# A change to a kernel

A Trainium2 kernel in Tile for eight cores. Each change is traced through the code before it is run; then its result is given, and at the end why.

## The inputs

From the reference program:

~~~python
kernel_name = 'mk_seq_preln_d2_jaxref_r8_1abd85'
~~~

The reference program's inputs, by name, type and shape, before any split over the cores:

~~~text
L0_attn_z: bfloat16 [2, 1024, 128]
L0_attn_wq: bfloat16 [128, 64]
L0_attn_wk: bfloat16 [128, 64]
L0_attn_wv: bfloat16 [128, 64]
L0_attn_fcq_w: bfloat16 [64, 1024]
L0_attn_fcq_b: bfloat16 [1024]
L0_attn_fck_w: bfloat16 [64, 1024]
L0_attn_fck_b: bfloat16 [1024]
L0_attn_fcv_w: bfloat16 [64, 1024]
L0_attn_fcv_b: bfloat16 [1024]
L0_attn_fco_w: bfloat16 [1024, 128]
L0_attn_fco_b: bfloat16 [128]
L0_ffn_router_w: bfloat16 [8, 128]
L0_ffn_up_proj: bfloat16 [8, 128, 256]
L0_ffn_down_proj: bfloat16 [8, 128, 128]
L1_attn_W_kv_down: bfloat16 [128, 128]
L1_attn_W_k_up: bfloat16 [128, 128]
L1_attn_W_v_up: bfloat16 [128, 128]
L1_attn_W_q: bfloat16 [128, 128]
L1_attn_W_q_rope: bfloat16 [128, 32]
L1_attn_W_k_rope: bfloat16 [128, 32]
L1_attn_W_o: bfloat16 [128, 128]
L1_ffn_Wr1: bfloat16 [128, 32]
L1_ffn_br1: bfloat16 [32]
L1_ffn_Wr2: bfloat16 [32, 8]
L1_ffn_br2: bfloat16 [8]
L1_ffn_Ws1: bfloat16 [128, 512]
L1_ffn_bs1: bfloat16 [512]
L1_ffn_Ws2: bfloat16 [512, 128]
L1_ffn_bs2: bfloat16 [128]
L1_ffn_We1: bfloat16 [8, 128, 512]
L1_ffn_be1: bfloat16 [8, 512]
L1_ffn_We2: bfloat16 [8, 512, 128]
L1_ffn_be2: bfloat16 [8, 128]
~~~

## The kernel

This version passes the check below. Parts that the changes do not touch are left out, as marked.

~~~python
import math
import ml_dtypes
import numpy as np
import concourse.bass as bass
import concourse.tile as tile
from concourse import mybir
F32 = mybir.dt.float32
BF = mybir.dt.bfloat16
U32 = mybir.dt.uint32
AF = mybir.ActivationFunctionType
ALU = mybir.AluOpType
AX = mybir.AxisListType
EPS = 1e-5
GROUP = [list(range(8))]
LO, HI = 1e-25, 1e25
def input_shard_spec():
    return {"L0_attn_z": ("core_a", None, None)}
def _tables():
    tab = np.zeros((4, 128, 544), np.float32)
    inv = 1.0 / 10000.0 ** (np.arange(0, 32, 2, dtype=np.float32) / 32)
    p = np.arange(128)
    for c in range(4):
# ... lines 23 to 27 left out
        key = 4 * (p % 32) + p // 32
        qry = 4 * np.arange(32) + c
        tab[c, :, 512:544] = np.where(key[:, None] <= qry[None, :], 0.0, -1e30)
    const = np.zeros((128, 128 + 8), np.float32)
    const[:, :128] = np.eye(128)
    const[:, 128:136] = np.arange(8)
    bfc = np.zeros((64, 1024), np.float32)
    rows = np.arange(64)
    m8 = (rows[:, None] // 8 == np.arange(8)[None, :]).astype(np.float32)
    bfc[:64, 0:1024] = np.repeat(m8, 128, axis=1)
    idn = np.zeros((128, 128 + 1024), np.float32)
    idn[:, :128] = np.eye(128)
    idn[:8, 128:] = np.repeat(np.eye(8), 128, axis=1)
    k = np.arange(512)
    ktok = 4 * (32 * (k // 128) + k % 32) + k % 128 // 32
    nat = np.where(ktok[None, None, :] <= (4 * p[None, :] + np.arange(4)[:, None])[:, :, None], 0.0, -1e30)
    return tab, const, bfc.astype(ml_dtypes.bfloat16), idn.astype(ml_dtypes.bfloat16), nat.astype(ml_dtypes.bfloat16)
def kernel(tc: tile.TileContext, ins: dict, outs: list) -> None:
# ... lines 46 to 61 left out
    ):
        def mtile(dt=F32, name="m"):
            return P.tile([128, 512 if dt == F32 else 1024], dt, name=name, tag="m", bufs=2)
        def stile(name="s"):
            return P.tile([128, 2, 512], F32, name=name, tag="S", bufs=2)
        def atile(name="acc"):
            return P.tile([128, 512], F32, name=name, tag="A", bufs=2)
        def load(name, shape, src, eng, dt=BF):
            t = W.tile(shape, dt, name=name)
            eng.dma_start(out=t[:], in_=src)
            return t
# ... lines 73 to 79 left out
        rows = W.tile([16, 128], BF, name="rows")
# ... lines 81 to 89 left out
        rhs1 = W.tile([128, 352], BF, name="rhs1")
# ... lines 91 to 98 left out
        qw = W.tile([128, 224], BF, name="qw")
# ... lines 100 to 103 left out
        tab = W.tile([128, 544], F32, name="tab")
# ... lines 105 to 108 left out
        wr2b = W.tile([33, 8], BF, name="wr2b")
# ... lines 110 to 113 left out
        we1 = W.tile([128, 9, 512], BF, name="we1")
        we2 = W.tile([128, 9, 4, 128], BF, name="we2")
        b2 = W.tile([128, 128], BF, name="b2")
        idb = idn[:]
        hm8 = bfc[:].rearrange("p (h q) -> p h q", h=8)
        idf = const[:, 0:128]
        iota8 = const[:, 128:136]
        E = {}
        safe = False
        mhalf = W.tile([128, 8], F32, name="mhalf")
        zva = W.tile([128, 8, 65], BF, name="zva")
        fcvT = W.tile([128, 8, 128], BF, name="fcvT")
        xo = W.tile([128, 2, 128], BF, name="xo")
        st = W.tile([128, 10, 6], F32, name="st")
        mv = W.tile([128, 10, 2], F32, name="mv")
        rstd = W.tile([128, 10], F32, name="rstd")
        zn = W.tile([128, 10, 128], BF, name="zn")
        zT = W.tile([128, 10, 128], BF, name="zT")
        wT = W.tile([64, 2, 128], BF, name="wT")
        keff = W.tile([128, 8, 128], BF, name="keff")
        qeff = W.tile([128, 8, 128], BF, name="qeff")
        bT = W.tile([128, 16], BF, name="bT")
        MX = [qeff, keff]
        qh = [W.tile([128, 8, 128], BF, name=f"qh{i}") for i in range(2)]
        Q2 = [W.tile([128, 16, 128], BF, name=f"q2_{i}") for i in range(2)]
        one = W.tile([128, 1], F32, name="one")
        def root(sl):
            n = sl.stop - sl.start
            nc.vector.tensor_scalar(out=rstd[:, sl], in0=mv[:, sl, 1], scalar1=EPS, scalar2=None, op0=ALU.add)
            return gp.tensor_tensor(out=rstd[:, sl], in0=rstd[:, sl], in1=mhalf[:, 0:n], op=ALU.pow)
        def stats(sl, src):
            for s in range(sl.start, sl.stop):
                nc.vector.bn_stats(out=st[:, s, :], in_=src(s))
        def aggr(sl):
            for s in range(sl.start, sl.stop):
                nc.vector.bn_aggr(out=mv[:, s, :], in_=st[:, s, :])
        def norm(sl, src):
            for s in range(sl.start, sl.stop):
                nc.vector.tensor_scalar(out=zn[:, s, :], in0=src(s), scalar1=mv[:, s, 0:1], scalar2=rstd[:, s:s + 1],
                                        op0=ALU.subtract, op1=ALU.mult)
        def own(s):
            return xo[:, s, :]
        def tok(s):
            return xa[:, s - 2, :]
        def qh_half(i, a, copy):
            ps = mtile()
            nc.tensor.matmul(ps[:], lhsT=rows[0:8, :], rhs=sel8[:, 512 * a:512 * a + 512], start=True, stop=False, skip_group_check=True)
            for k in range(4):
                nc.tensor.matmul(ps[:, 128 * k:128 * k + 128], lhsT=qeff[:, 4 * a + k, :], rhs=zT[:, i, :], start=False, stop=True,
                                 skip_group_check=True)
            copy(qh[i][:, 4 * a:4 * a + 4, :].rearrange("p j q -> p (j q)"), ps[:])
        def q2_half(i, a, copy):
            pe, po = mtile(), mtile()
            for k in range(4):
                j = 4 * a + k
                for o, p_ in ((0, pe), (64, po)):
                    nc.tensor.matmul(p_[:, 128 * k:128 * k + 128], lhsT=keff[o:o + 64, j, :], rhs=qh[i][o:o + 64, j, :],
                                     start=True, stop=True)
            dst = Q2[i][:, 8 * a:8 * a + 8, :].rearrange("p (j o) q -> p o j q", o=2)
            copy(dst[:, 0], pe[:].rearrange("p (j q) -> p j q", j=4))
            nc.vector.tensor_copy(dst[:, 1], po[:].rearrange("p (j q) -> p j q", j=4))
        def qk0(i, g, t):
            s_ = stile()
            for b in range(2):
                nc.tensor.matmul(s_[:, b, :], lhsT=zT[:, 2 + t, :],
                                 rhs=Q2[i][:, 8 * g + 4 * b:8 * g + 4 * b + 4, :].rearrange("p h q -> p (h q)"),
                                 start=True, stop=not safe)
                if safe:
                    nc.tensor.matmul(s_[:, b, :], lhsT=E["neg1"],
                                     rhs=MX[g][0:16, 4 * b:4 * b + 4, :].rearrange("p h q -> p (h q)"), start=False, stop=True)
            return s_
        def block_max(mxn):
            mxb = wt("mxb", [128, 16], BF)
            nc.vector.tensor_copy(mxb[:], mxn[:])
            ps = mtile(BF)
            nc.tensor.transpose(ps[0:16, 0:128], mxb[:], idb)
            mxT = xa[0:16, 1, :]
            nc.vector.tensor_copy(mxT, ps[0:16, 0:128])
            for g in range(2):
                nc.vector.tensor_tensor(out=MX[g][0:16, :, :], in0=idb[0:16, 8 * g:8 * g + 8].unsqueeze(2).to_broadcast([16, 8, 128]),
                                        in1=mxT.unsqueeze(1).to_broadcast([16, 8, 128]), op=ALU.mult)
        def max0(i):
            mxn = wt("mxn", [128, 16])
            for h in range(16):
                s_ = stile()
                for b in range(2):
                    nc.tensor.matmul(s_[:, b, :], lhsT=Q2[i][:, h, :], rhs=zT[:, 2 + 4 * b:6 + 4 * b, :].rearrange("p t k -> p (t k)"),
                                     start=True, stop=True)
                nc.vector.tensor_reduce(out=mxn[:, h:h + 1], in_=s_[:].rearrange("p b c -> p (b c)"), op=ALU.max, axis=AX.X)
            block_max(mxn)
        def max1(i, parts):
            mxn = wt("mxn", [128, 16])
            n = len(parts)
            for h in range(16):
                s_ = stile()
                for b, (kt, diag, _) in enumerate(parts):
# ... lines 210 to 212 left out
                    if diag:
                        nc.tensor.matmul(s_[:, b, :], lhsT=idb, rhs=wrm[:], start=False, stop=True)
                nc.vector.tensor_reduce(out=mxn[:, h:h + 1], in_=s_[:, 0:n, :].rearrange("p b c -> p (b c)"), op=ALU.max, axis=AX.X)
            block_max(mxn)
        wrm = W.tile([128, 512], BF, name="wrm")
        def busy(n):
            ps = atile()
            for _ in range(n):
                nc.tensor.matmul(ps[:], lhsT=wrm[:, 0:128], rhs=wrm[:], start=True, stop=True)
        ET = mybir.EngineType
        with tc.manual_schedule(engines={ET.PE, ET.Activation, ET.DVE, ET.Pool}):
# ... lines 224 to 256 left out
            ps = P.tile([128, 1024], BF, name="ztp", tag="A", bufs=2)
# ... lines 258 to 264 left out
            ps = P.tile([128, 1024], BF, name="ztp", tag="A", bufs=2)
# ... lines 266 to 274 left out
        def values():
            ps = mtile()
            for s in range(8):
                nc.tensor.matmul(ps[:, 64 * s:64 * s + 64], lhsT=zT[:, 2 + s, :], rhs=wv[:], start=True, stop=True)
            nc.vector.tensor_copy(zva[:, :, 0:64], ps[:].rearrange("p (s c) -> p s c", s=8))
        PT = [W.tile([128, 4, 16, 128], BF, name=f"ptd{i}") for i in range(2)]
        PTF = PT[0]
        VA = [W.tile([128, 4, 16, 9], BF, name=f"va{i}") for i in range(2)]
        h1T = [W.tile([33, 128], F32, name=f"h1T{i}") for i in range(2)]
        snd = [W.tile([128, 384], BF, name=f"snd{i}") for i in range(2)]
        gwb = [W.tile([128, 128], BF, name=f"gwb{i}") for i in range(2)]
        gw = [W.tile([128, 8], F32, name=f"gw{i}") for i in range(2)]
        for i in range(2):
            E[f"qb{i}"] = W.tile([128, 16, 128], BF, name=f"qb{i}")
        def late_consts():
# ... lines 290 to 300 left out
            for e in range(9):
                gp.tensor_tensor(out=we1[:, e, :], in0=we1[:, e, :], in1=wb[:, e, :], op=ALU.subtract)
            sy.dma_start(out=we1[0:1, 0:8, :], in_=ins["L1_ffn_be1"].rearrange("(o e) i -> o e i", o=1))
            sy.dma_start(out=we1[0:1, 8, :], in_=ins["L1_ffn_bs1"][:].rearrange("(o i) -> o i", o=1))
            for t in range(1, 4):
                gp.memset(PT[1][:, t, :, 0:32 * t], 0.0)
        def pool_consts():
            gp.memset(fcvT[:], 0.0)
            gp.memset(b2[:], 0.0)
            for i in range(2):
# ... lines 311 to 313 left out
                gp.memset(h1T[i][32:33, :], 1.0)
                gp.memset(gwb[i][:], 0.0)
                gp.memset(gwb[i][:, 8:9], 1.0)
                gp.memset(wt(f"xnd{i}", [128, 128])[:, 0:1], 1.0)
            for t in range(1, 4):
                gp.memset(PT[0][:, t, :, 0:32 * t], 0.0)
        def late_prep():
            for w in (rhs1, qw):
                gp.tensor_copy(w[:, 160:192], w[:, 64:96])
                gp.tensor_scalar(out=w[:, 192:208], in0=w[:, 80:96], scalar1=-1.0, scalar2=None, op0=ALU.mult)
                gp.tensor_copy(w[:, 208:224], w[:, 64:80])
            xb = W.tile([128, 2, 128], F32, name="xb")
            gp.tensor_tensor(out=xb[:], in0=xo[:], in1=fcob[:].unsqueeze(1).to_broadcast([128, 2, 128]), op=ALU.add)
            wr1f = W.tile([128, 32], F32, name="wr1f")
            wr2f = W.tile([33, 8], F32, name="wr2f")
            mskb = W.tile([128, 32], BF, name="mskb")
            E["wr1f"], E["wr2f"], E["mskb"] = wr1f, wr2f, mskb
            gp.tensor_tensor(out=wr1f[:], in0=wr1b[:], in1=wr1c[:], op=ALU.subtract)
            gp.tensor_copy(wr1f[0:1, :], br1b[:])
            gp.tensor_copy(wr2f[:], wr2b[:])
# ... lines 334 to 338 left out
            wkdT = W.tile([128, 128], BF, name="wkdT")
            rw0T = W.tile([128, 8], F32, name="rw0T")
# ... lines 341 to 351 left out
            U = W.tile([128, 8, 128], BF, name="U")
# ... lines 353 to 355 left out
                for k in range(4):
                    j = 4 * g + k
                    nc.tensor.matmul(ps[:, 128 * k:128 * k + 128], lhsT=fcvT[:, j, :], rhs=fco[:, j, :], start=True, stop=True)
                nc.vector.tensor_copy(U[:, 4 * g:4 * g + 4, :].rearrange("p j c -> p (j c)"), ps[:])
                yield
            ps = mtile()
            for j in range(8):
                nc.tensor.matmul(ps[:, 0:128], lhsT=bT[:, 8 + j:9 + j].to_broadcast([128, 128]), rhs=fco[:, j, :], start=(j == 0), stop=(j == 7))
            xres = W.tile([128, 2, 128], F32, name="xres")
            E["xres"] = xres
            nc.vector.tensor_tensor(out=xres[:], in0=xb[:], in1=ps[:, 0:128].unsqueeze(1).to_broadcast([128, 2, 128]), op=ALU.add)
            yield
            ps = mtile()
            nc.tensor.matmul(ps[:, 0:352], lhsT=wkdT[:], rhs=rhs1[:], start=True, stop=True)
            kvw = W.tile([128, 352], BF, name="kvw")
            E["kvw"] = kvw
            nc.vector.tensor_copy(kvw[:], ps[:, 0:352])
            yield
        rec = W.tile([128, 2, 32], F32, name="rec")
        def wt(name, shape, dt=F32):
            if name not in E:
                E[name] = W.tile(shape, dt, name=name)
            return E[name]
        def exp0(s_, t):
            pt = K.tile([128, 8, 128], BF, name="pt", tag="pt", bufs=7)
            nc.scalar.activation(pt[:].rearrange("p h q -> p (h q)"), s_[:].rearrange("p b c -> p (b c)"), AF.Exp, scale=0.125)
            return pt
        def av0(i, g, t, pt, acc):
            for h in range(8):
                a, k = acc[h // 4], h % 4
                nc.tensor.matmul(a[:, 65 * k:65 * k + 65], lhsT=pt[:, h, :], rhs=zva[:, t, :],
                                 start=(t == 0 and k == 0), stop=(t == 7), skip_group_check=True)
        def end0(i, g, acc):
            ctxT = wt(f"ctxT{i}", [128, 8, 128], BF)
            cn = K.tile([128, 8, 64], BF, name="cn")
            for b in range(2):
                av = acc[b][:, 0:260].rearrange("p (h d) -> p h d", d=65)
                rc = rec[:, i, 8 * g + 4 * b:8 * g + 4 * b + 4]
                nc.vector.reciprocal(rc, av[:, :, 64])
                nc.vector.tensor_tensor(out=cn[:, 4 * b:4 * b + 4, :], in0=av[:, :, 0:64], in1=rc.unsqueeze(2).to_broadcast([128, 4, 64]), op=ALU.mult)
            yield
            tp = mtile(BF)
            for k in range(4):
                nc.tensor.transpose(tp[:, 128 * k:128 * k + 128], cn[:, 2 * k:2 * k + 2, :].rearrange("p h d -> p (h d)"), idb)
            nc.vector.tensor_copy(ctxT[:, 4 * g:4 * g + 4, :].rearrange("p j q -> p (j q)"), tp[:, 0:512])
            yield
            yield
        def layernorm(x, key, ptile):
            s6 = wt("s6" + key, [128, 6])
            m2 = wt("m2" + key, [128, 2])
            rs = wt("rs" + key, [128, 1])
            rs2 = wt("rs2" + key, [128, 1])
            xn = wt("xn" + key, [128, 128])
            nc.vector.bn_stats(out=s6[:], in_=x)
            nc.vector.bn_aggr(out=m2[:], in_=s6[:])
            nc.vector.tensor_scalar(out=rs[:], in0=m2[:, 1:2], scalar1=EPS, scalar2=None, op0=ALU.add)
            nc.gpsimd.tensor_tensor(out=rs2[:], in0=rs[:], in1=mhalf[:, 0:1], op=ALU.pow)
            lo = 1 if key[0] == "d" else 0
            nc.vector.tensor_scalar(out=xn[:, lo:128], in0=x[:, lo:128], scalar1=m2[:, 0:1], scalar2=rs2[:], op0=ALU.subtract, op1=ALU.mult)
            yield
            ps = ptile()
            nc.tensor.transpose(ps[:, 0:128], xn[:], idf)
            return ps
        def gates(key, ix, x, sc, g1):
            ixf = wt("ixf" + key, [128, 2])
            t = wt("t" + key, [128, 1])
            w2 = wt("w2" + key, [128, 2])
            g2 = wt("g2" + key, [128, 8])
            nc.scalar.activation(t[:], x[:], AF.Tanh, scale=sc)
            nc.vector.tensor_copy(ixf[:], ix[:, 0:2])
            nc.vector.tensor_scalar(out=w2[:, 0:1], in0=t[:], scalar1=1.0, scalar2=0.25, op0=ALU.add, op1=ALU.mult)
            nc.vector.tensor_scalar(out=w2[:, 1:2], in0=t[:], scalar1=-0.25, scalar2=0.25, op0=ALU.mult, op1=ALU.add)
            nc.vector.tensor_scalar(out=g1[:], in0=iota8, scalar1=ixf[:, 0:1], scalar2=w2[:, 0:1], op0=ALU.is_equal, op1=ALU.mult)
            nc.vector.tensor_scalar(out=g2[:], in0=iota8, scalar1=ixf[:, 1:2], scalar2=w2[:, 1:2], op0=ALU.is_equal, op1=ALU.mult)
            nc.vector.tensor_tensor(out=g1[:], in0=g1[:], in1=g2[:], op=ALU.add)
        def moe0(i):
            key = f"a{i}"
            ctxT = E[f"ctxT{i}"]
            ps = mtile()
            for j in range(8):
                nc.tensor.matmul(ps[:, 0:128], lhsT=ctxT[:, j, :], rhs=E["U"][:, j, :], start=(j == 0), stop=(j == 7))
            x1 = wt(f"x1_{i}", [128, 128])
            nc.vector.tensor_tensor(out=x1[:], in0=ps[:, 0:128], in1=E["xres"][:, i, :], op=ALU.add)
            ps = yield from layernorm(x1[:], key, mtile)
            xT = wt("xT" + key, [128, 128], BF)
            xTf = wt("xTf" + key, [128, 128])
            nc.vector.tensor_copy(xT[:], ps[:, 0:128])
            nc.vector.tensor_copy(xTf[:], ps[:, 0:128])
            yield
            lg = wt("lg" + key, [128, 8])
            mx = wt("mx" + key, [128, 8])
            ix = wt("ix" + key, [128, 8], U32)
            dd = wt("dd" + key, [128, 1])
            g1 = wt("g1" + key, [128, 8])
            def upmm(s_, g, off):
                for k in range(4):
                    nc.tensor.matmul(s_[:, 128 * k:128 * k + 128], lhsT=upw[:, 4 * g + k, off:off + 128], rhs=xT[:], start=True, stop=True)
            def silu(g, sg, su):
                th = wt(f"th{g}", [128, 512], BF)
                nc.scalar.activation(th[:], sg[:], AF.Tanh, scale=0.5)
                us = su
                if i == 1:
                    us = wt(f"us{g}", [128, 512], BF)
                    nc.scalar.copy(us[:], su[:])
                return th, us
            def product(g, th, sg, us):
                u = wt(f"u{g}", [128, 512], BF)
                nc.vector.scalar_tensor_tensor(out=u[:], in0=th[:], scalar=1.0, in1=sg[:], op0=ALU.add, op1=ALU.mult)
                hid = wt(f"hid{g}", [128, 512], BF)
                nc.vector.tensor_tensor(out=hid[:], in0=u[:], in1=us[:], op=ALU.mult)
                return hid
            ps = mtile()
            nc.tensor.matmul(ps[:, 0:8], lhsT=xTf[:], rhs=E["rw0T"][:], start=True, stop=True)
            nc.vector.tensor_copy(lg[:], ps[:, 0:8])
            sg = mtile()
            upmm(sg, 0, 0)
            yield
            su = mtile()
            upmm(su, 0, 128)
            th, us = silu(0, sg, su)
            nc.vector.max(out=mx[:], in_=lg[:])
            nc.vector.max_index(out=ix[:], in_max=mx[:], in_values=lg[:])
            nc.vector.tensor_tensor(out=dd[:], in0=mx[:, 0:1], in1=mx[:, 1:2], op=ALU.subtract)
            yield
            hids = [product(0, th, sg, us)]
            if i == 0:
                yield
                yield
            sg = mtile()
            upmm(sg, 1, 0)
            yield
            su = mtile()
            upmm(su, 1, 128)
            th, us = silu(1, sg, su)
            gates(key, ix, dd, 0.5, g1)
            yield
            hids.append(product(1, th, sg, us))
            yield
            if i == 0:
                yield
                yield
            x2 = wt(f"x2_{i}", [128, 128])
            x2b = wt(f"x2b_{i}", [128, 128])
            for g in range(2):
                ps = mtile()
                for k in range(4):
                    nc.tensor.matmul(ps[:, 128 * k:128 * k + 128], lhsT=hids[g][:, 128 * k:128 * k + 128],
                                     rhs=dnw[:, 4 * g + k, :], start=True, stop=True)
                for k in range(4):
                    ei = 4 * g + k
                    pk = ps[:, 128 * k:128 * k + 128]
                    if ei == 1:
                        nc.vector.tensor_scalar(out=x2b[:], in0=pk, scalar1=g1[:, 1:2], scalar2=None, op0=ALU.mult)
                        continue
                    dst = x2b if ei % 2 else x2
                    nc.vector.scalar_tensor_tensor(out=dst[:], in0=pk, scalar=g1[:, ei:ei + 1],
                                                   in1=(x1 if ei == 0 else dst)[:], op0=ALU.mult, op1=ALU.add)
                yield
            nc.vector.tensor_tensor(out=x2[:], in0=x2[:], in1=x2b[:], op=ALU.add)
        def qkv1(i):
            key = f"b{i}"
            ps = yield from layernorm(E[f"x2_{i}"][:], key, mtile)
            sd = snd[i]
            nc.vector.tensor_copy(sd[:, 256:384], ps[:, 0:128])
            xT = sd[:, 256:384]
            yield
            kvw = E["kvw"]
            pk, pq = mtile(), mtile()
            for p_, w in ((pk, kvw), (pq, qw)):
                nc.tensor.matmul(p_[0:96, 0:128], lhsT=w[:, 0:96], rhs=xT, start=True, stop=True)
                nc.tensor.matmul(p_[0:96, 128:256], lhsT=w[:, 96:192], rhs=xT, start=True, stop=True)
                nc.tensor.matmul(p_[64:96, 256:384], lhsT=w[:, 192:224], rhs=xT, start=True, stop=True)
            cs = tab[64:96, 128 * i:128 * i + 128]
            sn = tab[64:96, 256 + 128 * i:256 + 128 * i + 128]
            t1 = wt("t1" + key, [128, 2, 128])
            t2 = wt("t2" + key, [128, 2, 128])
            qn = wt("qn" + key, [64, 2, 128], BF)
            if i == 1:
                nc.scalar.copy(sd[0:64, 0:256], pk[0:64, 0:256])
            else:
                nc.vector.tensor_copy(sd[0:64, 0:256], pk[0:64, 0:256])
            for a, p_ in ((0, pk), (1, pq)):
                if a == 1:
                    (nc.scalar.copy if i == 1 else nc.vector.tensor_copy)(qn[:].rearrange("p a q -> p (a q)"), pq[0:64, 0:256])
                nc.vector.tensor_tensor(out=t1[64:96, a, :], in0=p_[64:96, 0:128], in1=cs, op=ALU.mult)
                nc.vector.tensor_tensor(out=t2[64:96, a, :], in0=p_[64:96, 256:384], in1=sn, op=ALU.mult)
                if a == 0:
                    nc.vector.tensor_tensor(out=sd[64:96, 0:256].rearrange("p (a q) -> p a q", a=2),
                                            in0=t1[64:96, 0:1, :].to_broadcast([32, 2, 128]),
                                            in1=t2[64:96, 0:1, :].to_broadcast([32, 2, 128]), op=ALU.add)
            ev = wt(f"ev{i}", [128, 8, 384], BF)
            with tc.collective(replica_groups=GROUP, shared_outs=[ev[:]], sems=1) as cc:
                cc.remote_dma_broadcast_einops(ev[:], sd[:], remote_sem=cc.sems[0], repeat="R p f -> S p R f")
                cc.wait_inc(cc.sems[0], 16, acquire=[ev[:]])
            Qb = wt(f"qb{i}", [128, 16, 128], BF)
            qr = wt("qr" + key, [128, 128], BF)
            nc.vector.tensor_tensor(out=qr[64:96], in0=t1[64:96, 1, :], in1=t2[64:96, 1, :], op=ALU.add)
            for a in range(2):
                nc.vector.tensor_tensor(out=Qb[0:64, 8 * a:8 * a + 8, :], in0=hm8,
                                        in1=qn[:, a:a + 1, :].to_broadcast([64, 8, 128]), op=ALU.mult)
                E[f"qdone{i}"] = nc.vector.tensor_copy(Qb[64:96, 8 * a:8 * a + 8, :], qr[64:96].unsqueeze(1).to_broadcast([32, 8, 128]))
            yield
        def recv1(i):
            kvw = E["kvw"]
            kg = wt(f"kg{i}", [128, 12, 128], BF)
            nc.vector.tensor_copy(kg[:].rearrange("p f (c r) -> p f c r", c=4),
                                  E[f"ev{i}"][:, bass.ds(bidx * 4, 4), :].rearrange("p c (f r) -> p f c r", r=32))
            ps = atile() if i == 0 else mtile()
            yield
            for t in range(4):
                nc.tensor.matmul(ps[:, 128 * t:128 * t + 128], lhsT=kg[:, 8 + t, :], rhs=kvw[:, 224:352], start=True, stop=True)
            E[f"va{i}"] = (nc.scalar.copy if i == 0 else nc.vector.tensor_copy)(VA[i][:, :, :, 0:8], ps[:].rearrange("p (t h d) -> p t h d", t=4, h=16))
            yield
        SC = 1.0 / math.sqrt(40.0)
        def chunks1(diag):
            for t in range(4):
                lo = 32 * t if diag else 0
                if 128 - lo > 64:
                    yield t, lo, 0, 8
                    yield t, lo, 8, 16
                else:
                    yield t, lo, 0, 16
# ... lines 578 to 594 left out
        def exp1(s_, PTt, t, lo, h0, h1):
            n = 128 - lo
            nh = (h1 - h0) // 2
            nc.scalar.activation(PTt[:, t, h0:h1, lo:128].rearrange("p (b h) q -> p b h q", b=2),
                                 s_[:, :, 0:nh * n].rearrange("p b (h q) -> p b h q", h=nh), AF.Exp, scale=SC)
        def av1(acc, PTt, V, t, h0, h1, first, last):
            for h in range(h0, h1):
                nc.tensor.matmul(acc[:, 9 * h:9 * h + 9], lhsT=PTt[:, t, h, :], rhs=V[:, t, h, :],
                                 start=(first and h == 0), stop=last, skip_group_check=True)
        def end1(i, acc):
            key = f"c{i}"
            av = acc[:, 0:144].rearrange("p (h d) -> p h d", d=9)
            rc = rec[:, i, 16:32]
            nc.vector.reciprocal(rc, av[:, :, 8])
            an = wt("an" + key, [128, 16, 8], BF)
            nc.vector.tensor_tensor(out=an[:], in0=av[:, :, 0:8], in1=rc.unsqueeze(2).to_broadcast([128, 16, 8]), op=ALU.mult)
            yield
            tp = acc[:, 256:320].bitcast(BF)
            nc.tensor.transpose(tp, an[:].rearrange("p h d -> p (h d)"), idb)
            aT = wt("aT" + key, [128, 128], BF)
            nc.vector.tensor_copy(aT[:], tp)
            yield
            nc.tensor.matmul(acc[:, 384:512], lhsT=aT[:], rhs=wo[:], start=True, stop=True)
            x3 = wt(f"x3_{i}", [128, 128])
            nc.vector.tensor_tensor(out=x3[:], in0=acc[:, 384:512], in1=E[f"x2_{i}"][:], op=ALU.add)
        def attn1(i, parts):
            seq = [(kt, dg, PTt) + c for kt, dg, PTt in parts for c in chunks1(dg)]
            if safe:
                max1(i, parts)
            acc = atile()
            n = len(seq)
            ss = {}
            def qk(k):
                if k < n:
                    kt, dg, PTt, t, lo, h0, h1 = seq[k]
                    ss[k] = qk1(i, kt, dg, t, lo, h0, h1)
            qk(0)
            qk(1)
            tl = seq[-1][3]
            def av(k):
                kt, dg, PTt, t, lo, h0, h1 = seq[k]
                av1(acc, PTt, VA[kt], t, h0, h1, k == 0, kt == parts[-1][0] and t == tl)
            for k in range(n):
                kt, dg, PTt, t, lo, h0, h1 = seq[k]
                exp1(ss.pop(k), PTt, t, lo, h0, h1)
                if k:
                    av(k - 1)
                qk(k + 2)
                yield
            av(n - 1)
            yield
            yield from end1(i, acc)
        def router1(i):
            key = f"d{i}"
            xT = wt("xT" + key, [128, 128], BF)
            ps = yield from layernorm(E[f"x3_{i}"][:], key, mtile)
            xTf = wt("xTf" + key, [128, 128])
            nc.vector.tensor_copy(xT[:], ps[:, 0:128])
            nc.vector.tensor_copy(xTf[:], ps[:, 0:128])
            yield
            ps = mtile()
            nc.tensor.matmul(ps[0:32, 0:128], lhsT=E["wr1f"][:], rhs=xTf[:], start=True, stop=True)
            nc.vector.tensor_scalar(out=h1T[i][0:32, :], in0=ps[0:32, 0:128], scalar1=0.0, scalar2=None, op0=ALU.max)
            yield
            nc.tensor.matmul(ps[:, 128:136], lhsT=h1T[i][:], rhs=E["wr2f"][:], start=True, stop=True)
            lg = wt("lg" + key, [128, 8])
            mx = wt("mx" + key, [128, 8])
            ix = wt("ix" + key, [128, 8], U32)
            tt = wt("tt" + key, [128, 8])
            ee = wt("ee" + key, [128, 2, 8])
            sm = wt("sm" + key, [128, 1])
            pd = wt("pd" + key, [128, 1])
            g1 = wt("g1" + key, [128, 8])
            nc.vector.tensor_copy(lg[:], ps[:, 128:136])
            nc.vector.max(out=mx[:], in_=lg[:])
            nc.vector.tensor_scalar(out=tt[:], in0=mx[:], scalar1=mx[:, 0:1], scalar2=None, op0=ALU.subtract)
            nc.scalar.activation(tt[:], tt[:], AF.Tanh, scale=0.5)
            nc.vector.max_index(out=ix[:], in_max=mx[:], in_values=lg[:])
            yield
            nc.vector.tensor_scalar(out=ee[:, 0, :], in0=tt[:], scalar1=1.0, scalar2=None, op0=ALU.add)
            nc.vector.tensor_scalar(out=ee[:, 1, :], in0=tt[:], scalar1=-1.0, scalar2=1.0, op0=ALU.mult, op1=ALU.add)
            nc.vector.reciprocal(ee[:, 1, :], ee[:, 1, :])
            nc.vector.tensor_tensor(out=ee[:, 0, :], in0=ee[:, 0, :], in1=ee[:, 1, :], op=ALU.mult)
            nc.vector.tensor_reduce(out=sm[:], in_=ee[:, 0, :], op=ALU.add, axis=AX.X)
            nc.vector.reciprocal(sm[:], sm[:])
            nc.vector.scalar_tensor_tensor(out=pd[:], in0=ee[:, 0, 0:1], scalar=ee[:, 0, 1:2], in1=sm[:], op0=ALU.subtract, op1=ALU.mult)
            gates(key, ix, pd, 0.25, g1)
            nc.vector.tensor_scalar(out=gw[i][:, 0:8], in0=g1[:], scalar1=2.0, scalar2=None, op0=ALU.mult)
            nc.vector.tensor_scalar(out=gwb[i][:, 0:8], in0=g1[:], scalar1=2.0, scalar2=None, op0=ALU.mult)
            yield
            ptr = ps[:, 256:320].bitcast(BF)
            nc.tensor.transpose(ptr, gwb[i][:], idb)
            gT = wt("gT" + key, [128, 128], BF)
            nc.vector.tensor_copy(gT[:], ptr)
            yield
        def experts1(i):
            key = f"d{i}"
            xT = E["xT" + key]
            pairs = [[0, 1], [2, 3], [4, 5], [6, 7], [8]]
            hid = {}
            def up(es):
                ne = len(es)
                s_ = stile()
                for b, e in enumerate(es):
                    for k in range(4):
                        nc.tensor.matmul(s_[:, b, 128 * k:128 * k + 128], lhsT=we1[:, e, 128 * k:128 * k + 128], rhs=xT[:],
                                         start=True, stop=True)
                hd = K.tile([128, 2, 4, 128], BF, name="hid1", tag="pt", bufs=7)
                nc.scalar.activation(hd[:, 0:ne].rearrange("p b k q -> p b (k q)"), s_[:, 0:ne, :], AF.Silu)
                for b, e in enumerate(es):
                    hid[e] = hd[:, b]
            y = wt("y" + key, [128, 128])
            y2 = wt("y2" + key, [128, 128])
            yb = wt(f"yb{i}", [128, 128], BF)
            def down(es):
                pd_ = atile()
                for j, e in enumerate(es):
                    for k in range(4):
                        nc.tensor.matmul(pd_[:, 128 * j:128 * j + 128], lhsT=hid[e][:, k, :], rhs=we2[:, e, k, :], start=(k == 0),
                                         stop=(k == 3 and e != 8), skip_group_check=True)
                    if e == 8:
                        nc.tensor.matmul(pd_[:, 128 * j:128 * j + 128], lhsT=E["gT" + key][:], rhs=b2[:], start=False, stop=True, skip_group_check=True)
                for j, e in enumerate(es):
                    pj = pd_[:, 128 * j:128 * j + 128]
                    g = None if e == 8 else gw[i][:, e:e + 1]
                    if e == 8:
                        nc.vector.tensor_tensor(out=yb[:], in0=pj, in1=y[:], op=ALU.add)
                    elif e == 1:
                        nc.vector.tensor_scalar(out=y2[:], in0=pj, scalar1=g, scalar2=None, op0=ALU.mult)
                    else:
                        dst = y2 if e % 2 else y
                        nc.vector.scalar_tensor_tensor(out=dst[:], in0=pj, scalar=g, in1=(E[f"x3_{i}"] if e == 0 else dst)[:],
                                                       op0=ALU.mult, op1=ALU.add)
                    if e == 7:
                        nc.vector.tensor_tensor(out=y[:], in0=y[:], in1=y2[:], op=ALU.add)
            for k in range(3):
                up(pairs[k])
                yield
            down([0, 1, 2, 3])
            yield
            up(pairs[3])
            yield
            up(pairs[4])
            yield
            down([4, 5, 6, 7])
            down([8])
            yield
            yg = W.tile([128, 8, 128], BF, name=f"yg{i}") if f"yg{i}" not in E else E[f"yg{i}"]
            E[f"yg{i}"] = yg
            with tc.collective(replica_groups=GROUP, shared_outs=[yg[:]], sems=1) as cc:
                cc.remote_dma_broadcast_einops(yg[:], yb[:], remote_sem=cc.sems[0], repeat="R p f -> S p R f")
                cc.wait_inc(cc.sems[0], 16, acquire=[yg[:]])
            ov = out.rearrange("b (i p c) d -> i p b c d", i=2, p=128, c=4)[i]
            nc.sync.dma_start(out=ov, in_=yg[:].rearrange("p (b c) d -> p b c d", b=2))
        def layer0():
            seq = [(i, g, t) for i in range(2) for g in range(2) for t in range(8)]
            n = len(seq)
            ss = {}
            def qk(k):
                if k < n:
                    ss[k] = qk0(*seq[k])
            ss[0], ss[1] = pre
            acc = None
            for k in range(n):
                i, g, t = seq[k]
                if t == 0:
                    acc = (atile(), atile())
                pt = exp0(ss.pop(k), t)
                qk(k + 2)
                if k == 0:
                    values()
                    qh_half(0, 1, nc.vector.tensor_copy)
                    q2_half(0, 1, nc.vector.tensor_copy)
                    late_consts()
                if k == 2:
                    for a in range(2):
                        qh_half(1, a, nc.vector.tensor_copy)
                        q2_half(1, a, nc.vector.tensor_copy)
                    run(late_prep())
                av0(i, g, t, pt, acc)
                if t == 7:
                    with tc.high_priority():
                        run(end0(i, g, acc))
                    if g == 1 and i == 0:
                        run(moe0(i))
                        run(qkv1(i))
        def run(g, n=None):
            while n is None or n > 0:
                if next(g, g) is g:
                    break
                n = None if n is None else n - 1
        def both(*gs):
            for g in gs:
                yield from g
        ext = W.tile([128, 4], F32, name="ext")
        allbad = W.tile([128, 8, 2], BF, name="allbad")
        flag = W.tile([128, 1], mybir.dt.int32, name="flag")
        def check():
            ones = W.tile([128, 128], BF, name="ones")
            okb = W.tile([128, 2], BF, name="okb")
            nbad = W.tile([128, 2], BF, name="nbad")
            gp.memset(ones[:], 1.0)
            allrec = rec[:].rearrange("p i h -> p (i h)")
            nc.vector.tensor_reduce(out=ext[:, 0:1], in_=allrec, op=ALU.max, axis=AX.X)
            nc.vector.tensor_reduce(out=ext[:, 1:2], in_=allrec, op=ALU.min, axis=AX.X)
            nc.vector.tensor_scalar(out=ext[:, 2:3], in0=ext[:, 0:1], scalar1=HI, scalar2=None, op0=ALU.is_le)
            nc.vector.tensor_scalar(out=ext[:, 3:4], in0=ext[:, 1:2], scalar1=LO, scalar2=None, op0=ALU.is_ge)
            nc.vector.tensor_tensor(out=okb[:, 0:1], in0=ext[:, 2:3], in1=ext[:, 3:4], op=ALU.mult)
            ps = mtile()
            nc.tensor.matmul(ps[:, 0:1], lhsT=ones[:], rhs=okb[:, 0:1], start=True, stop=True)
            nc.vector.tensor_scalar(out=nbad[:], in0=ps[:, 0:1].to_broadcast([128, 2]), scalar1=-1.0, scalar2=128.0, op0=ALU.mult, op1=ALU.add)
            with tc.collective(replica_groups=GROUP, shared_outs=[allbad[:]], sems=1) as cc:
                cc.remote_dma_broadcast_einops(allbad[:], nbad[:], remote_sem=cc.sems[0], repeat="R p f -> S p R f")
                cc.wait_inc(cc.sems[0], 16, acquire=[allbad[:]])
        layer0()
        A = attn1(0, [(0, True, PT[0])])
        M = both(moe0(1), qkv1(1))
        with tc.manual_schedule(engines={ET.DVE}):
            with tc.high_priority():
                run(M, 2)
            run(recv1(0))
            run(A, 7)
            with tc.high_priority():
                run(M)
        gens = {"x": A, "k": recv1(1), "r": router1(0), "a": attn1(1, [(0, False, PTF), (1, True, PT[1])]),
                "e": experts1(0), "t": router1(1), "f": experts1(1)}
        def merge(order):
            for g in order:
                if g == "c":
                    check()
                elif g.isupper():
                    run(gens[g.lower()])
                else:
                    run(gens[g], 1)
        with tc.manual_schedule(engines={ET.PE, ET.Activation, ET.DVE}):
            merge("ax" "ax" "ax" "axr" "ak" "ak" "ar" "ar" "ar" "ar" "ar" "a" "a" "a")
            merge("XKR" "a" "e" "a" "e" "a" "a" "t" "e" "t" "e" "e" "c" "e" "f" "t" "f" "e" "t" "f" "t" "E" "t" "F")
        assert all(next(g, None) is None for g in gens.values())
        nc.vector.tensor_reduce(out=ext[:, 0:1], in_=allbad[:, :, 0], op=ALU.add, axis=AX.X)
        nc.vector.tensor_copy(flag[:], ext[:, 0:1])
        rv = nc.values_load(flag[0:1, 0:1], min_val=0, max_val=1024)
        with tc.If(rv > 0, preferred_fallthrough_block=False):
            safe = True
            E["neg1"] = xa[0:16, 0, :]
            nc.vector.memset(E["neg1"], -1.0)
            sy.dma_start(out=wrm[:], in_=nat_d[bass.ds(cidx, 1)].rearrange("o p w -> (o p) w"))
            for t in range(1, 4):
                gp.memset(PT[0][:, t, :, 0:32 * t], 0.0)
            for i in range(2):
                max0(i)
                for g in range(2):
                    acc = (atile(), atile())
                    for t in range(8):
                        av0(i, g, t, exp0(qk0(i, g, t), t), acc)
                    run(end0(i, g, acc))
                run(moe0(i))
                run(qkv1(i))
                run(recv1(i))
            parts = [[(0, True, PT[0])], [(0, False, PTF), (1, True, PT[1])]]
            for i in range(2):
                run(attn1(i, parts[i]))
                run(router1(i))
                run(experts1(i))
~~~

## The check

Each version is built for the chip and then run in the instruction-level simulator with its race detector on. The run must end, and the outputs must be finite and agree with the reference within bounds. A version can fail by a data race, a semaphore race, a deadlock, NaN or inf, wrong values, a read of memory that it has not written, or a refusal by the build. The simulator fills memory that was never written with NaN and refuses most reads of bytes that still belong to an earlier tile. Tile gives a tile its slot at its first write; tiles of one tag take their slots in the order in which the code first writes them, while other ready work may be reordered; a deadlock over slots is found when the kernel is built.

## Change 1, to the kernel above

~~~diff
--- before.py
+++ after.py
@@ -416,18 +416,18 @@
             ps = ptile()
             nc.tensor.transpose(ps[:, 0:128], xn[:], idf)
             return ps
-        def gates(key, ix, x, sc, g1):
+        def masks(key, ix, half):
             ixf = wt("ixf" + key, [128, 2])
+            m1, m2, ga, gb = (wt(n + key, [128, 8]) for n in ("m1", "mm2", "ga", "gb"))
+            nc.vector.tensor_copy(ixf[:], ix[:, 0:2])
+            nc.vector.tensor_scalar(out=m1[:], in0=iota8, scalar1=ixf[:, 0:1], scalar2=half, op0=ALU.is_equal, op1=ALU.mult)
+            nc.vector.tensor_scalar(out=m2[:], in0=iota8, scalar1=ixf[:, 1:2], scalar2=half, op0=ALU.is_equal, op1=ALU.mult)
+            nc.vector.tensor_tensor(out=ga[:], in0=m1[:], in1=m2[:], op=ALU.add)
+            nc.vector.tensor_tensor(out=gb[:], in0=m1[:], in1=m2[:], op=ALU.subtract)
+        def gates(key, x, sc, g):
             t = wt("t" + key, [128, 1])
-            w2 = wt("w2" + key, [128, 2])
-            g2 = wt("g2" + key, [128, 8])
             nc.scalar.activation(t[:], x[:], AF.Tanh, scale=sc)
-            nc.vector.tensor_copy(ixf[:], ix[:, 0:2])
-            nc.vector.tensor_scalar(out=w2[:, 0:1], in0=t[:], scalar1=1.0, scalar2=0.25, op0=ALU.add, op1=ALU.mult)
-            nc.vector.tensor_scalar(out=w2[:, 1:2], in0=t[:], scalar1=-0.25, scalar2=0.25, op0=ALU.mult, op1=ALU.add)
-            nc.vector.tensor_scalar(out=g1[:], in0=iota8, scalar1=ixf[:, 0:1], scalar2=w2[:, 0:1], op0=ALU.is_equal, op1=ALU.mult)
-            nc.vector.tensor_scalar(out=g2[:], in0=iota8, scalar1=ixf[:, 1:2], scalar2=w2[:, 1:2], op0=ALU.is_equal, op1=ALU.mult)
-            nc.vector.tensor_tensor(out=g1[:], in0=g1[:], in1=g2[:], op=ALU.add)
+            nc.vector.scalar_tensor_tensor(out=g, in0=E["gb" + key][:], scalar=t[:], in1=E["ga" + key][:], op0=ALU.mult, op1=ALU.add)
         def moe0(i):
             key = f"a{i}"
             ctxT = E[f"ctxT{i}"]
@@ -478,6 +478,7 @@
             nc.vector.tensor_tensor(out=dd[:], in0=mx[:, 0:1], in1=mx[:, 1:2], op=ALU.subtract)
             yield
             hids = [product(0, th, sg, us)]
+            masks(key, ix, 0.25)
             if i == 0:
                 yield
                 yield
@@ -487,7 +488,7 @@
             su = mtile()
             upmm(su, 1, 128)
             th, us = silu(1, sg, su)
-            gates(key, ix, dd, 0.5, g1)
+            gates(key, dd, 0.5, g1[:])
             yield
             hids.append(product(1, th, sg, us))
             yield
@@ -661,26 +662,24 @@
             mx = wt("mx" + key, [128, 8])
             ix = wt("ix" + key, [128, 8], U32)
             tt = wt("tt" + key, [128, 8])
-            ee = wt("ee" + key, [128, 2, 8])
             sm = wt("sm" + key, [128, 1])
             pd = wt("pd" + key, [128, 1])
-            g1 = wt("g1" + key, [128, 8])
             nc.vector.tensor_copy(lg[:], ps[:, 128:136])
             nc.vector.max(out=mx[:], in_=lg[:])
             nc.vector.tensor_scalar(out=tt[:], in0=mx[:], scalar1=mx[:, 0:1], scalar2=None, op0=ALU.subtract)
-            nc.scalar.activation(tt[:], tt[:], AF.Tanh, scale=0.5)
             nc.vector.max_index(out=ix[:], in_max=mx[:], in_values=lg[:])
             yield
-            nc.vector.tensor_scalar(out=ee[:, 0, :], in0=tt[:], scalar1=1.0, scalar2=None, op0=ALU.add)
-            nc.vector.tensor_scalar(out=ee[:, 1, :], in0=tt[:], scalar1=-1.0, scalar2=1.0, op0=ALU.mult, op1=ALU.add)
-            nc.vector.reciprocal(ee[:, 1, :], ee[:, 1, :])
-            nc.vector.tensor_tensor(out=ee[:, 0, :], in0=ee[:, 0, :], in1=ee[:, 1, :], op=ALU.mult)
-            nc.vector.tensor_reduce(out=sm[:], in_=ee[:, 0, :], op=ALU.add, axis=AX.X)
+            nc.scalar.activation(tt[:], tt[:], AF.Tanh, scale=-0.5)
+            masks(key, ix, 0.5)
+            nc.vector.tensor_scalar(out=tt[:], in0=tt[:], scalar1=1.0, scalar2=None, op0=ALU.add)
+            nc.vector.reciprocal(tt[:], tt[:])
+            nc.vector.tensor_reduce(out=sm[:], in_=tt[:], op=ALU.add, axis=AX.X)
+            nc.vector.tensor_scalar(out=sm[:], in0=sm[:], scalar1=-4.0, scalar2=None, op0=ALU.add)
             nc.vector.reciprocal(sm[:], sm[:])
-            nc.vector.scalar_tensor_tensor(out=pd[:], in0=ee[:, 0, 0:1], scalar=ee[:, 0, 1:2], in1=sm[:], op0=ALU.subtract, op1=ALU.mult)
-            gates(key, ix, pd, 0.25, g1)
-            nc.vector.tensor_scalar(out=gw[i][:, 0:8], in0=g1[:], scalar1=2.0, scalar2=None, op0=ALU.mult)
-            nc.vector.tensor_scalar(out=gwb[i][:, 0:8], in0=g1[:], scalar1=2.0, scalar2=None, op0=ALU.mult)
+            nc.vector.scalar_tensor_tensor(out=pd[:], in0=tt[:, 1:2], scalar=1.0, in1=sm[:], op0=ALU.subtract, op1=ALU.mult)
+            yield
+            gates(key, pd, -0.25, gw[i][:, 0:8])
+            nc.vector.tensor_copy(gwb[i][:, 0:8], gw[i][:, 0:8])
             yield
             ptr = ps[:, 256:320].bitcast(BF)
             nc.tensor.transpose(ptr, gwb[i][:], idb)
@@ -800,6 +799,7 @@
             nc.vector.tensor_scalar(out=ext[:, 2:3], in0=ext[:, 0:1], scalar1=HI, scalar2=None, op0=ALU.is_le)
             nc.vector.tensor_scalar(out=ext[:, 3:4], in0=ext[:, 1:2], scalar1=LO, scalar2=None, op0=ALU.is_ge)
             nc.vector.tensor_tensor(out=okb[:, 0:1], in0=ext[:, 2:3], in1=ext[:, 3:4], op=ALU.mult)
+            yield
             ps = mtile()
             nc.tensor.matmul(ps[:, 0:1], lhsT=ones[:], rhs=okb[:, 0:1], start=True, stop=True)
             nc.vector.tensor_scalar(out=nbad[:], in0=ps[:, 0:1].to_broadcast([128, 2]), scalar1=-1.0, scalar2=128.0, op0=ALU.mult, op1=ALU.add)
@@ -817,18 +817,16 @@
             with tc.high_priority():
                 run(M)
         gens = {"x": A, "k": recv1(1), "r": router1(0), "a": attn1(1, [(0, False, PTF), (1, True, PT[1])]),
-                "e": experts1(0), "t": router1(1), "f": experts1(1)}
+                "e": experts1(0), "t": router1(1), "f": experts1(1), "c": check()}
         def merge(order):
             for g in order:
-                if g == "c":
-                    check()
-                elif g.isupper():
+                if g.isupper():
                     run(gens[g.lower()])
                 else:
                     run(gens[g], 1)
         with tc.manual_schedule(engines={ET.PE, ET.Activation, ET.DVE}):
-            merge("ax" "ax" "ax" "axr" "ak" "ak" "ar" "ar" "ar" "ar" "ar" "a" "a" "a")
-            merge("XKR" "a" "e" "a" "e" "a" "a" "t" "e" "t" "e" "e" "c" "e" "f" "t" "f" "e" "t" "f" "t" "E" "t" "F")
+            merge("ax" "ax" "ax" "axr" "ak" "ak" "ar" "ar" "ar" "ar" "ar" "ar" "a" "a")
+            merge("XKR" "a" "e" "a" "e" "a" "a" "t" "e" "e" "e" "c" "t" "e" "f" "t" "ff" "C" "t" "e" "t" "f" "t" "E" "f" "t" "F")
         assert all(next(g, None) is None for g in gens.values())
         nc.vector.tensor_reduce(out=ext[:, 0:1], in_=allbad[:, :, 0], op=ALU.add, axis=AX.X)
         nc.vector.tensor_copy(flag[:], ext[:, 0:1])
~~~

### Trace

1. Hunks, in order.
   - `gates` is split. `masks(key, ix, half)` builds `m1`, `mm2`, `ga`, `gb` ([128, 8] F32, SBUF, pool W). `gates(key, x, sc, g)` is a Tanh plus one `scalar_tensor_tensor`. `w2`, `g2` go.
   - `moe0`: `masks(key, ix, 0.25)` after the first `product`; `gates(key, dd, 0.5, g1[:])`.
   - `router1`: `ee` and its `g1` go. Softmax is rewritten in `tt`, a `yield` is added before `gates`, which now writes `gw[i]` directly; `gwb[i]` is copied from it.
   - `check`: a `yield` before its `mtile()` (tag "m", 2 bufs), so it becomes a generator.
   - `gens` gains "c"; both `merge` strings change.

2. Gate algebra. `ga` = half·(oh1+oh2) and `gb` = half·(oh1−oh2). The new line gives gb·t+ga = half·((1+t)oh1 + (1−t)oh2). The removed `w2` lines gave 0.25(1+t) and 0.25(1−t), so half = 0.25 matches in `moe0`. The router multiplied by 2.0 afterwards, so 0.5 matches there.

3. Names. Does a new name collide in `E`? `layernorm` owns "m2"+key, and the new mask uses "mm2"+key. "m1a0", "gaa0", "gba0" and the like appear nowhere else in the print. `E["gb" + key]` is created by `masks`, which runs earlier in the same generator: in `moe0` before the optional yields, in `router1` before the new `yield`. Operands of the `tensor_scalar` and `scalar_tensor_tensor` lines are SBUF F32 on VectorE; a `[P, 1]` pointer beside an immediate is two scalars, and the Trainium skill says immediates are fp32 and pointer scalars may be read per partition. Closed.

4. Router softmax. Let T = tanh(0.5·d), with d = mx − mx0 ≤ 0. Scale −0.5 gives −T; adding 1 gives 1−T in [1, 2]; the reciprocal is r = 1/(1−T). Since e^d = (1+T)/(1−T) = 2r − 1, the sum of eight r is (S+8)/2, and adding −4.0 gives S/2, with S ≥ 1, so no zero divide. `sm` = 2/S. `pd` = (r1 − 1)·2/S = (e1 − 1)/S, the negative of the old value, and scale −0.25 restores the sign. The values agree.

5. Steps of `router1`, counted by `next`. 1: layernorm up to its yield. 2: transpose, `xT`, `xTf`. 3: first matmul, `h1T`. 4: `lg`, `mx`, `tt`, `ix`. 5: Tanh, `masks`, `pd`, then the new `yield`. 6: `gates(key, pd, -0.25, gw[i][:, 0:8])` and `gwb`. 7: transpose and `gT`. The eighth call ends it. Previously `gw` was written in step 5.

6. First `merge`. "r" runs once in "axr" and six times in "ar", total 7; "a" totals 3+1+2+6+2 = 14. `attn1(1)` has 8 chunks undiagonal plus 6 diagonal = 14, then one yield, then two in `end1`: 17 yields, 18 calls. The second string supplies four more "a", so `x3_1` is written before the first "t". "XKR" finishes `router1(0)` before the first "e", so `gw[0]` and `gT` precede `experts1(0)`. Clean for i = 0.

7. Steps of `experts1`. `for k in range(3): up(pairs[k])` with a yield each gives calls 1, 2, 3. Call 4 resumes after the third yield and runs `down([0, 1, 2, 3])`. Call 5 is `up(pairs[3])`, 6 is `up(pairs[4])`, 7 is `down([4, 5, 6, 7])` and `down([8])`, 8 the collective.
   The "e" calls: 2, then "e" "e" "e" to 5, 6 after t2, 7 after t4, then "E". No loss there.

8. Second `merge` for "t" and "f", in order: t1, c, t2, f1, t3, f2 and f3 (from "ff"), C, t4, e, t5, f4, t6, E, f5, t7, F.
   f1 needs `E["xTd1"]`: the tile is named in t1 and written in t2. Closed by that order.

9. Does f4 find the gates? f4 is `down([0, 1, 2, 3])` with i = 1. Its vector part takes `g = None if e == 8 else gw[i][:, e:e + 1]`, so it reads `gw[1][:, 0:1]` to `gw[1][:, 3:4]`. The only printed writer of `gw[1]` on this path is `gates` in t6. t6 stands after f4 in the string. In the former string, "f" ran three times before t5 (`gw` written there), and call 4 came only inside "F", so reads followed the write. The new yield moved the write one call later, and "f" moved one call earlier.

10. Could something order or initialise it anyway? Tile derives dependencies from the code order of accesses; here the read is traced before the write, so the relation is write-after-read and the write waits for the read. Under `manual_schedule` with DVE, the `down` operations also precede the gate on that queue. `gw` is declared as `W.tile([128, 8], F32, name=f"gw{i}")`. The printed part of `pool_consts` sets `h1T`, `gwb`, `xnd`, not `gw`; lines 311 to 313 are left out, as are parts of `late_consts` and `late_prep`, and are not guessed at. If they did set `gw`, the sums over experts 0 to 3 would use that constant instead of the gates. The `If(rv > 0)` branch recomputes only when the check flags bad extremes, and it comes after this read.

11. Remaining places. PSUM tag "m": router `ps` is live from t3 to t7, and "C" adds one tile, released by `nbad` on DVE before t4. That is two live in two slots. Deferring `check`'s collective past f3 still leaves `allbad` complete before `tensor_reduce` on it, since "C" precedes the end of the merge. `gens["c"]` is drained by "C". `yield` returns None, so the final assert accepts every generator and would not report a miscount.

12. Weighing. The algebra, names, PSUM slots and `check` split hold. One certain fault remains: f4 reads `gw[1]` one call before t6 first writes it, on every schedule. The forecast is a refused read of never-written memory; NaN or wrong values would be the lesser alternatives, should an unseen line have filled `gw`.

Verdict before the run: it reads memory that it has not written, or goes out of bounds (chance of passing: 4 in 100).

### Result

The version read memory that it had not written, or went out of bounds.

~~~text
concourse.bass_interp.WorkerFailure: Worker process crashed during simulation: 1 (exit code 1), 2 (exit code 1), 3 (exit code 1), 4 (exit code 1), 5 (exit code 1), 6 (exit code 1), 7 (exit code 1), 8 (exit code 1)
Worker 1 raised RuntimeError: Attempt to read data for sbuf tensor gw1_316 (id: 65) accessed memory that's uninitialized
(The other workers' errors are in this exception's `raised`, and on stderr.)
~~~

## Trying a fix

Step 9 found it: the message's gw1, read uninitialized by worker 1, is `gw[1]`; `down([0, 1, 2, 3])` in f4 reads it one call before t6's `gates` writes it. Swapping those adjacent calls keeps the new `yield` and the other work's order.

~~~diff
--- before.py
+++ after.py
@@ -827,5 +827,5 @@
         with tc.manual_schedule(engines={ET.PE, ET.Activation, ET.DVE}):
             merge("ax" "ax" "ax" "axr" "ak" "ak" "ar" "ar" "ar" "ar" "ar" "ar" "a" "a")
-            merge("XKR" "a" "e" "a" "e" "a" "a" "t" "e" "e" "e" "c" "t" "e" "f" "t" "ff" "C" "t" "e" "t" "f" "t" "E" "f" "t" "F")
+            merge("XKR" "a" "e" "a" "e" "a" "a" "t" "e" "e" "e" "c" "t" "e" "f" "t" "ff" "C" "t" "e" "t" "t" "f" "E" "f" "t" "F")
         assert all(next(g, None) is None for g in gens.values())
         nc.vector.tensor_reduce(out=ext[:, 0:1], in_=allbad[:, :, 0], op=ALU.add, axis=AX.X)
~~~

Now t6 writes `gw[1]` before f4 reads it; t7 still makes `gT` before "F" reaches `down([8])`. The calls number the same. Tag "m" holds at most two live tiles, and the tenth `hid1` in seven "pt" slots reuses one freed by e7. `gw[0]` was already written before e4. The remaining risk is a second fault behind the first, in the rewritten softmax or the split check, whose traces hold. Chance of passing: 92 in 100.

The patched version passed the check.

The run confirms that t6 before f4 closes the fault, and shows no second one in the simulator; the patched version was not run on a chip. The swap cures it. The new `yield` and the split `check` stay. By the code, dropping the new `yield` would also put the write of `gw[1]` in t5, before f4, but it would take back that part of the change.

## Why change 1 failed

Code order decides: Tile derives a dependency from the order in which accesses are written, so a read written before the first write has nothing to wait for. The rule comes from the settled behaviour of Tile and from the run. Before the change "f" reached its fourth call only inside "F", after the fifth "t". On a chip, by the code, experts 0 to 3 would be weighted by whatever bytes the tile held, not by gates.

The trace in hindsight. Step 9 decided it, and the recounts in steps 5 to 8 hold. Step 10 left open whether unprinted lines of `pool_consts`, `late_consts` or `late_prep` set `gw`; the failing run settles that the bytes read had no writer. That run left the algebra of steps 2 and 4 open; it reached the simulator, so the build had found no deadlock over the PSUM slots of step 11. The passing run of the patched version agrees with that algebra, within the bounds of the check.

To carry over. When a `yield` is added to a generator that a hand-written `merge` string steps, or the string itself is changed, recount for each tile passed between generators which call writes it and which call first reads it. Do it for every generator whose letters moved, since a final assert on `next(g, None) is None` does not report a miscount.
